# A change to a kernel

A Trainium2 kernel in raw Bass. Each change is traced through the code before it is run; then its result is given, and at the end why.

## The inputs

From the reference program:

~~~python
kernel_name = 'mk_xattn_ffn_d1_seqx_r4_6b61cf'
~~~

The reference program's inputs, by name, type and shape:

~~~text
x: float32 [16, 512, 256]
ctx_1024: float32 [16, 1601, 256]
mask_BxSxS2_ik1: int32 [16, 512, 1601]
L0_xattn_Wq: float32 [256, 256]
L0_xattn_bq: float32 [256]
L0_xattn_Wk: float32 [256, 256]
L0_xattn_bk: float32 [256]
L0_xattn_Wv: float32 [256, 256]
L0_xattn_bv: float32 [256]
L0_xattn_ln_gamma: float32 [256]
L0_xattn_ln_beta: float32 [256]
L0_ffn_wg: float32 [256, 8]
L0_ffn_w1: float32 [8, 256, 1024]
L0_ffn_b1: float32 [8, 1024]
L0_ffn_w2: float32 [8, 1024, 256]
L0_ffn_b2: float32 [8, 256]
~~~

## The kernel

This version passes the check below. Parts that the changes do not touch are left out, as marked.

~~~python
from contextlib import ExitStack
import concourse.bass as bass
from concourse import mybir
ALU = mybir.AluOpType
ACT = mybir.ActivationFunctionType
AX = mybir.AxisListType
F32 = mybir.dt.float32
F32R = mybir.dt.float32r
BF16 = mybir.dt.bfloat16
I32 = mybir.dt.int32
U32 = mybir.dt.uint32
P = 128
NB, SQ, D = 16, 512, 256
SK = 1601
KT = D // P
QT = SQ // P
NT = NB * QT
JF = SK // P
JR = SK - JF * P
JT = JF + 1
PIECES = [(0, 4), (4, 7), (7, 10), (10, JT)]
CH = 512
NC = (SK + CH - 1) // CH
CW = 2 * ((SK + 2 * NC - 1) // (2 * NC))
SKP = NC * CW
EXPERTS, HID = 8, 1024
TOKENS = NB * SQ
CAP = TOKENS // EXPERTS
ROW = D + 4
SCALE = 1.0 / float(D) ** 0.5
EPS = 1e-5
MASKED = -1e30
NOWHERE = 65536.0
FIRST_STEP, LAST_STEP = -QT, NT + QT
class Pipeline:
    def __init__(self, name, first, loop_from, period, loops, last):
        self.name = name
        self.first, self.loop_from, self.period, self.loops, self.last = first, loop_from, period, loops, last
    def run(self, eng, step):
        counts = [eng.alloc_register(f"{self.name}{n}") for n in range(3)]
        for t in range(self.first, self.loop_from):
            step(At(self, t))
        with eng.Fori(0, self.loops) as it:
            for u in range(self.period):
                step(At(self, self.loop_from + u, it, counts))
        for t in range(self.loop_from + self.loops * self.period, self.last + 1):
            step(At(self, t))
class At:
    def __init__(self, pipe, t, it=None, counts=()):
        self.pipe, self.t, self.it, self.counts = pipe, t, it, counts
        self.batch, self.quarter = t // QT, t % QT
    def value(self, f):
        v = f(self.t)
        if self.it is None:
            return v
        by = f(self.t + self.pipe.period) - v
        assert all(f(self.t + n * self.pipe.period) == v + n * by for n in range(self.pipe.loops))
        return v + self.it * by
    def count(self, f):
        v = self.value(f)
        assert not isinstance(v, int) or v > 0, "a wait for nothing"
        return v
    def ahead(self, eng, *fs):
        counts = [self.count(f) for f in fs]
        for n, v in enumerate(counts):
            if not isinstance(v, int):
                eng.reg_mov(self.counts[n], v)
                counts[n] = self.counts[n]
        return counts
ATTENTION = Pipeline("attention", FIRST_STEP, 2 * QT, 2 * QT, NB // 2 - 2, LAST_STEP)
def tile_ok(t):
    return 0 <= t < NT
def batch_ok(b):
    return 0 <= b < NB
def turn_groups(t):
    out = []
# ... lines 77 to 80 left out
    b, r = t // QT + 1, t % QT
    if batch_ok(b):
        out.append(("ctx", b, 2 * r))
    if tile_ok(t - 3):
        out.append(("xn2", t - 3, 0))
    if batch_ok(b):
        out.append(("ctx", b, 2 * r + 1))
        if r == 1:
# ... lines 89 to 92 left out
def small_groups(t):
    out = []
    if tile_ok(t - 2):
        out.append(("value", t - 2))
    if tile_ok(t - 3):
        out.append(("logits", t - 3))
    b, r = t // QT + 1, t % QT
    if batch_ok(b) and r == 2:
        out.append(("keybias", b))
    if batch_ok(b - 2) and r == 3:
        out.append(("places", b - 2))
    return out
SETUP_TURNS = [("setup", 0, n) for n in range(3)]
SPLIT_KINDS = ("probs", "ctx", "qk")
TURNS = SETUP_TURNS + [g for t in range(FIRST_STEP, LAST_STEP + 1) for g in turn_groups(t)]
TURN_NO = {g: n for n, g in enumerate(TURNS)}
SPLITS = {g: n for n, g in enumerate(g for g in TURNS if g[0] in SPLIT_KINDS)}
SETUP_SMALL = [("setup", 0)]
READ_BY_ACT = ("logits",)
SMALLS = SETUP_SMALL + [g for t in range(FIRST_STEP, LAST_STEP + 1) for g in small_groups(t)]
SMALL_NO = {g: n for n, g in enumerate(SMALLS)}
SMALL_READ = {g: n for n, g in enumerate(g for g in SMALLS if g[0] not in READ_BY_ACT)}
def nth(table, group, t0, per=1):
    kind, of, *rest = group
    def f(t):
        shift = (t - t0) // per
        return table[(kind, of + shift, *rest)] + 1
    return f
def attention(nc, dram, keep):
    with ExitStack() as ctx:
        def sb(name, shape, dt=F32):
            return ctx.enter_context(nc.sbuf_tensor(name, shape, dt))
        def sem(name):
            return ctx.enter_context(nc.semaphore(name))
# ... lines 127 to 187 left out
        below = sb("below", [P, QT, EXPERTS])
        gates = sb("gates", [P, QT, EXPERTS])
        gsum = sb("gsum", [P, QT])
        tied = sb("tied", [P, QT, EXPERTS])
        pick = sb("pick", [P, QT])
        onehot = sb("onehot", [P, QT, EXPERTS], BF16)
        added = sb("added", [P, EXPERTS])
        count = sb("count", [P, EXPERTS])
        countb = sb("countb", [P, EXPERTS], BF16)
        placed = sb("placed", [P, QT, EXPERTS])
        place = sb("place", [P, QT])
        base = sb("base", [P, QT])
        over = sb("over", [P, QT])
        slotf = sb("slotf", [P, QT])
        slot = [sb(f"slot{n}", [P, QT], U32) for n in range(2)]
        blank = sb("blank", [P, ROW])
        scores = ctx.enter_context(nc.psum_tensor("scores", [P, NC, CH], F32))
        turn = [ctx.enter_context(nc.psum_tensor(f"turn{n}", [P, CH], F32)) for n in range(2)]
        outp = ctx.enter_context(nc.psum_tensor("outp", [P, CH], F32))
        small = ctx.enter_context(nc.psum_tensor("small", [P, CH], F32))
        S = {}
        for name in ("consts weights_in bcast_in blank_set blanks_out "
                     "turn_full turn_evac turn_low small_full small_read logits_read setup_done "
                     "x_in ctx_in0 ctx_in1 ctx_in2 ctx_in3 mask_in xres_in0 xres_in1 xres_in2 xres_in3 "
                     "scores_full mask_ready max_raw max_full max_neg exp_done sum_inv "
                     "out_full attn_ready ctx_hi_done ctx_lo_done xres_beta "
                     "value_set bn1_set mv1_set var1 rstd1 scaled_set x1_done bn2_set mv2_set var2 rstd2 xn2_done "
                     "bnx_set mvx_set varx rstdx xnorm_done "
                     "best_set below_set gates_done tied_set pick_set onehot_done added_set count_set countb_set "
                     "placed_set place_set base_set over_set part_set slot_ready gsum_set gate_done token_set token_next "
                     "store0 store1 scatter0 scatter1").split():
            S[name] = sem(name)
        MET = (S["consts"], 14)
        store_done = [S["store0"], S["store1"]]
        scatter_done = [S["scatter0"], S["scatter1"]]
        ctx_in_done = [S[f"ctx_in{n}"] for n in range(QT)]
        xres_in = [S[f"xres_in{n}"] for n in range(4)]
        x_v = dram["x"].rearrange("b (i p) d -> b p i d", p=P)
        ctx_v = dram["ctx"]
        mask_v = dram["mask"].rearrange("b (i p) k -> (b i) p k", p=P)
        x_t = dram["x"].rearrange("b (i p) d -> (b i) p d", p=P)
        out_t = dram["out"].rearrange("b (i p) d -> (b i) p d", p=P)
        slots = dram["slots"]
        def piece_keys(q):
            j0, j1 = PIECES[q]
            return slice(j0 * P, min(j1 * P, SK))
        def piece_in(at, eng):
            loads = 2 if at.quarter == QT - 1 else 1
            eng.wait_ge(ctx_in_done[at.quarter], at.count(lambda t: 16 * loads * (t // QT + 2)))
        block = ctx.enter_context(nc.Block())
        @block.sync
        def _(sp):
            def load_piece(nb, q):
                j0, j1 = PIECES[q]
                full = min(j1, JF)
                sp.dma_start(ctx_in[:, j0:full, :], ctx_v[nb, j0 * P:full * P, :].rearrange("(j p) d -> p j d", p=P)) \
                    .then_inc(ctx_in_done[q], 16)
                if j1 == JT:
                    sp.dma_start(ctx_in[0:JR, JF, :], ctx_v[nb, JF * P:SK, :]).then_inc(ctx_in_done[q], 16)
            sp.dma_start(xb[:], x_v[0]).then_inc(S["x_in"], 16)
            load_piece(0, 0)
            for dst, src in ((wq, "wq"), (wk, "wk"), (wv, "wv"), (wg, "wg")):
                sp.dma_start(dst[:], dram[src].rearrange("(k p) n -> p k n", p=P)).then_inc(S["weights_in"], 16)
            for dst, src in ((bq, "bq"), (bk, "bk")):
                sp.dma_start(dst[:], dram[src].rearrange("(k p) -> p k", p=P), allow_slow_non_contiguous=True).then_inc(S["weights_in"], 16)
# ... lines 253 to 256 left out
            def step(at):
                t, b, r = at.t, at.batch, at.quarter
                if tile_ok(t - 3):
                    count, = at.ahead(sp, lambda t: t - 2)
                    sp.wait_ge(*MET)
                    sp.wait_ge(S["x1_done"], count)
                    sp.dma_start(out_t[at.value(lambda t: t - 3)],
                                 row[(t - 3) // QT % 2][:, (t - 3) % QT, 0:D]).then_inc(store_done[(t - 3) // QT % 2], 16)
                if tile_ok(t + 1):
                    if tile_ok(t):
                        count, = at.ahead(sp, lambda t: t + 1)
                        sp.wait_ge(*MET)
                        sp.wait_ge(S["mask_ready"], count)
                    sp.dma_start(mask_in[:], mask_v[at.value(lambda t: t + 1)]).then_inc(S["mask_in"], 16)
                if tile_ok(t):
                    if tile_ok(t - 4):
                        count, = at.ahead(sp, lambda t: t - 3)
                        sp.wait_ge(*MET)
                        sp.wait_ge(S["x1_done"], count)
                    sp.dma_start(xres[t % 4][:], x_t[at.value(lambda t: t)]).then_inc(xres_in[t % 4], 16)
                if t == -1:
                    sp.wait_ge(S["blank_set"], 3)
                    sp.dma_start(slots.rearrange("(p n) w -> p n w", p=P),
                                 blank[:].unsqueeze(1).broadcast_to([P, TOKENS // P, ROW])) \
                        .then_inc(S["blanks_out"], 16)
                nb, q = (t - 2) // QT + 2, (t - 2) % QT
                if 0 < nb < NB:
                    turn_full, ctx_hi_done, ctx_lo_done = at.ahead(sp, nth(TURN_NO, ("ctx", nb - 1, 2 * q + 1), t, QT),
                        lambda t: t + QT - 1,
                        lambda t: t + QT - 1)
                    sp.wait_ge(*MET)
                    sp.wait_ge(S["turn_full"], turn_full)
                    sp.wait_ge(S["ctx_hi_done"], ctx_hi_done)
                    sp.wait_ge(S["ctx_lo_done"], ctx_lo_done)
                    load_piece(at.value(lambda t: (t - 2) // QT + 2), q)
                if 0 < b + 2 < NB and r == 3:
                    count, = at.ahead(sp, nth(TURN_NO, ("xn", b + 1, 1), t, QT))
                    sp.wait_ge(*MET)
                    sp.wait_ge(S["turn_full"], count)
                    sp.dma_start(xb[:], x_v[at.value(lambda t: t // QT + 2)]).then_inc(S["x_in"], 16)
            ATTENTION.run(sp, step)
            for n in range(2):
                sp.wait_ge(store_done[n], 16 * NT // 2)
                sp.wait_ge(scatter_done[n], 16 * NT // 2)
        @block.gpsimd
        def _(pool):
            g = nc.gpsimd
            g.memset(ident[:], 0.0).then_inc(S["consts"], 1)
            g.memset(tri[:], 0.0).then_inc(S["consts"], 1)
            g.memset(ones[:], 1.0).then_inc(S["consts"], 1)
            g.memset(halves[:], -0.5).then_inc(S["consts"], 1)
            for n in range(2):
                g.memset(mask_add[n][:, SK:SKP], MASKED).then_inc(S["consts"], 1)
                for part in (ctxT_hi[n], ctxT_lo[n]):
                    g.memset(part[:, :, SK:SKP].bitcast(F32), 0.0).then_inc(S["consts"], 1)
            g.iota(rank[:], pattern=[[0, QT], [-1, EXPERTS]], base=EXPERTS, channel_multiplier=0,
                   allow_small_or_imprecise_dtypes=True).then_inc(S["consts"], 1)
            g.iota(token[:], pattern=[[P, QT]], base=0, channel_multiplier=1,
                   allow_small_or_imprecise_dtypes=True).then_inc(S["consts"], 1)
            pool.wait_ge(S["consts"], 12)
            g.affine_select(out=ident[:], in_=ident[:], compare_op=ALU.not_equal, fill=1.0, base=0,
                            pattern=[[-1, P]], channel_multiplier=1).then_inc(S["consts"], 1)
            g.affine_select(out=tri[:], in_=tri[:], compare_op=ALU.is_ge, fill=1.0, base=0,
                            pattern=[[-1, P]], channel_multiplier=1).then_inc(S["consts"], 1)
            g.memset(blank[:, 0:D + 3], 0.0).then_inc(S["blank_set"], 1)
            g.memset(blank[:, D + 3:ROW], NOWHERE).then_inc(S["blank_set"], 1)
            g.memset(countb[:], 0.0).then_inc(S["blank_set"], 1)
            pool.wait_ge(S["bcast_in"], 48)
            def low_part(at, b, r):
                j0, j1 = PIECES[r]
                full = min(j1, JF)
                par = b % 2
                pool.wait_ge(S["ctx_hi_done"], at.count(lambda t: t + QT + 1))
                last = g.tensor_tensor(out=ctx_lo[par][:, j0:full, :], in0=ctx_in[:, j0:full, :],
                                       in1=ctx_hi[par][:, j0:full, :].bitcast(F32), op=ALU.subtract)
                if j1 == JT:
                    last = g.tensor_tensor(out=ctx_lo[par][0:JR, JF, :], in0=ctx_in[0:JR, JF, :],
                                           in1=ctx_hi[par][0:JR, JF, :].bitcast(F32), op=ALU.subtract)
                last.then_inc(S["ctx_lo_done"], 1)
            def step(at):
                t, b, r = at.t, at.batch, at.quarter
                if tile_ok(t - 3):
                    pool.wait_ge(S["var2"], at.count(lambda t: t - 2))
                    k = (t - 3) // QT % 2
                    g.tensor_tensor(out=row[k][:, (t - 3) % QT, D + 1:D + 2], in0=ve2[:], in1=halves[:, 0:1],
                                    op=ALU.pow).then_inc(S["rstd2"], 1)
                if tile_ok(t - 2):
                    pool.wait_ge(S["var1"], at.count(lambda t: t - 1))
                    g.tensor_tensor(out=rstd1[:], in0=ve1[:], in1=halves[:, 0:1], op=ALU.pow).then_inc(S["rstd1"], 1)
                if batch_ok(b + 1) and r == 0:
                    pool.wait_ge(S["varx"], at.count(lambda t: t // QT + 2))
                    g.tensor_tensor(out=rstdx[:], in0=vex[:], in1=halves[:], op=ALU.pow).then_inc(S["rstdx"], 1)
                if batch_ok(b - 2) and r == 0:
                    k = b % 2
                    slot_ready, gate_done, token_set = at.ahead(pool, lambda t: t // QT - 1,
                        lambda t: t // QT - 1,
                        lambda t: t // QT - 1)
                    pool.wait_ge(*MET)
                    pool.wait_ge(S["slot_ready"], slot_ready)
                    pool.wait_ge(S["gate_done"], gate_done)
                    pool.wait_ge(S["token_set"], token_set)
                    if b == 2:
                        pool.wait_ge(S["blanks_out"], 16)
                    for i in range(QT):
                        g.indirect_dma_start(
                            out=slots, out_offset=bass.IndirectOffsetOnAxis(ap=slot[k][:, i:i + 1], axis=0),
                            in_=row[k][:, i, :], in_offset=None, bounds_check=TOKENS - 1, oob_is_err=False) \
                            .then_inc(scatter_done[k], 16)
                if batch_ok(b + 1):
                    low_part(at, b + 1, r)
                if tile_ok(t - 1):
                    pool.wait_ge(xres_in[(t - 1) % 4], at.count(lambda t: 16 * ((t - 1) // 4 + 1)))
                    g.tensor_tensor(out=xres[(t - 1) % 4][:], in0=xres[(t - 1) % 4][:], in1=beta_all[:],
                                    op=ALU.add).then_inc(S["xres_beta"], 1)
            ATTENTION.run(pool, step)
        @block.scalar
        def _(act):
            a = nc.scalar
            def evac(at, group, t0, per, out, in_, **kw):
                act.wait_ge(S["turn_full"], at.count(nth(TURN_NO, group, t0, per)))
                a.activation(out, in_, kw.pop("func", ACT.Copy), **kw).then_inc(S["turn_evac"], 1)
            def ctx_high(at, i):
                par = (at.batch + 1) % 2
                g = ("ctx", at.batch + 1, i)
                keys = piece_keys(i // 2)
                evac(at, g, at.t, QT, ctxT_hi[par][:, i % 2, keys], turn[TURN_NO[g] % 2][:, 0:keys.stop - keys.start])
            for n, dst in enumerate((wq_t, wk_t, mqk)):
                act.wait_ge(S["turn_full"], n + 1)
                a.activation(dst[:].rearrange("p k n -> p (k n)"), turn[n % 2][:], ACT.Copy).then_inc(S["turn_evac"], 1)
            def step(at):
                t, b, r = at.t, at.batch, at.quarter
                if tile_ok(t - 1):
                    for c in range(NC):
                        g = ("probs", t - 1, c)
                        bank = turn[TURN_NO[g] % 2]
                        if c < NC - 1:
                            dst, src = probsT_hi[:, 4 * c:4 * c + 4, :].rearrange("p j q -> p (j q)"), bank[:]
                        else:
                            dst, src = probsT_hi[0:JR, JF, :], bank[0:JR, 0:P]
                        evac(at, g, t, 1, dst, src)
# ... lines 397 to 399 left out
                if tile_ok(t):
                    act.wait_ge(S["max_neg"], at.count(lambda t: t + 1))
                    a.activation(probs[:], probs[:], ACT.Exp, bias=negmax[:, t % 2:t % 2 + 1], scale=SCALE,
                                 accum_out=rowsum[:, t % 2:t % 2 + 1]).then_inc(S["exp_done"], 1)
                if batch_ok(b + 1):
                    par = (b + 1) % 2
                    ctx_high(at, 2 * r)
# ... lines 407 to 413 left out
                if tile_ok(t - 3):
                    g = ("xn2", t - 3, 0)
                    evac(at, g, t, 1, xn2T[:].rearrange("p k q -> p (k q)"), turn[TURN_NO[g] % 2][:, 0:KT * P])
                if batch_ok(b + 1):
                    ctx_high(at, 2 * r + 1)
                if tile_ok(t - 1):
# ... lines 420 to 423 left out
                if tile_ok(t - 3):
                    act.wait_ge(S["small_full"], at.count(nth(SMALL_NO, ("logits", t - 3), t)))
                    if (t - 3) % QT == 0 and t - 3 > 0:
                        act.wait_ge(S["below_set"], at.count(lambda t: (t - 3) // QT))
                    a.activation(logits[:, (t - 3) % QT, :], small[:, 0:EXPERTS], ACT.Copy) \
                        .then_inc(S["logits_read"], 1)
                if batch_ok(b + 1):
                    if r == 1:
                        for k in range(KT):
                            g = ("xn", b + 1, k)
                            evac(at, g, t, QT, xnT[:, k, :], turn[TURN_NO[g] % 2][:])
                    if r == 2:
                        for m in range(KT):
                            g = ("qk", b + 1, m)
                            evac(at, g, t, QT, qkT_hi[par][:, m, :], turn[TURN_NO[g] % 2][:],
                                 func=ACT.Identity, bias=qbias[:, m:m + 1])
                if batch_ok(b - 1) and r == 2:
                    act.wait_ge(S["below_set"], at.count(lambda t: t // QT))
                    a.activation(gates[:].rearrange("p i e -> p (i e)"), below[:].rearrange("p i e -> p (i e)"),
# ... lines 443 to 445 left out
        def _(dve):
            v = nc.vector
            TT, TS, STT = v.tensor_tensor, v.tensor_scalar, v.scalar_tensor_tensor
# ... lines 449 to 461 left out
            def low(at, group, t0, per, out, psum, hi, bias=None):
                dve.wait_ge(S["turn_evac"], at.count(nth(TURN_NO, group, t0, per)))
                if bias is None:
                    ins = TT(out=out, in0=psum, in1=hi.bitcast(F32), op=ALU.subtract)
                else:
                    ins = STT(out=out, in0=psum, scalar=bias, in1=hi.bitcast(F32), op0=ALU.add, op1=ALU.subtract)
                ins.then_inc(S["turn_low"], 1)
            def probs_low(at, c):
                t = at.t
                g = ("probs", t - 1, c)
                bank = turn[TURN_NO[g] % 2]
                if c < NC - 1:
                    sl = lambda a: a[:, 4 * c:4 * c + 4, :].rearrange("p j q -> p (j q)")
                    low(at, g, t, 1, sl(probsT_lo), bank[:], sl(probsT_hi))
                else:
                    low(at, g, t, 1, probsT_lo[0:JR, JF, :], bank[0:JR, 0:P], probsT_hi[0:JR, JF, :])
            def mask_prep(at):
                dve.wait_ge(S["mask_in"], at.count(lambda t: 16 * (t + 2)))
                TS(mask_add[(at.t + 1) % 2][:, 0:SK], mask_in[:], 0.0, MASKED, ALU.is_equal, ALU.mult) \
                    .then_inc(S["mask_ready"], 1)
            def ctx_low(at, i):
                par = (at.batch + 1) % 2
                g = ("ctx", at.batch + 1, i)
                keys = piece_keys(i // 2)
                low(at, g, at.t, QT, ctxT_lo[par][:, i % 2, keys], turn[TURN_NO[g] % 2][:, 0:keys.stop - keys.start],
                    ctxT_hi[par][:, i % 2, keys])
            def step(at):
                t, b, r = at.t, at.batch, at.quarter
                if tile_ok(t - 1):
                    dve.wait_ge(S["exp_done"], at.count(lambda t: t))
                    v.reciprocal(rsum[:, (t - 1) % 2:(t - 1) % 2 + 1], rowsum[:, (t - 1) % 2:(t - 1) % 2 + 1]) \
                        .then_inc(S["sum_inv"], 1)
                    probs_low(at, 0)
                if tile_ok(t - 3):
                    k, i = (t - 3) // QT % 2, (t - 3) % QT
                    x1 = row[k][:, i, 0:D]
                    dve.wait_ge(S["rstd1"], at.count(lambda t: t - 2))
                    dve.wait_ge(S["xres_beta"], at.count(lambda t: t - 2))
                    dve.wait_ge(S["scaled_set"], at.count(lambda t: t - 2))
                    if i == 0 and (t - 3) // QT >= 2:
                        dve.wait_ge(store_done[k], at.count(lambda t: 16 * QT * ((t - 3) // QT // 2)))
                        dve.wait_ge(scatter_done[k], at.count(lambda t: 16 * QT * ((t - 3) // QT // 2)))
                    STT(out=x1, in0=scaled[:], scalar=rstd1[:], in1=xres[(t - 3) % 4][:],
                        op0=ALU.mult, op1=ALU.add).then_inc(S["x1_done"], 1)
                if tile_ok(t - 1):
                    probs_low(at, 1)
                if tile_ok(t - 3):
                    dve.wait_ge(S["x1_done"], at.count(lambda t: t - 2))
                    v.bn_stats(bn2[:], x1).then_inc(S["bn2_set"], 1)
                if tile_ok(t - 1):
                    probs_low(at, 2)
                if tile_ok(t - 3):
                    bn2_set, = at.ahead(dve, lambda t: t - 2)
                    dve.wait_ge(*MET)
                    dve.wait_ge(S["bn2_set"], bn2_set)
                    v.bn_aggr(mv2[:], bn2[:]).then_inc(S["mv2_set"], 1)
                if tile_ok(t - 1):
                    probs_low(at, 3)
                if tile_ok(t - 3):
                    dve.wait_ge(S["mv2_set"], at.count(lambda t: t - 2))
                    v.tensor_scalar_add(ve2[:], mv2[:, 1:2], EPS).then_inc(S["var2"], 1)
                    v.tensor_copy(row[k][:, i, D:D + 1], mv2[:, 0:1])
                if tile_ok(t):
                    o = t % 2
                    scores_full, mask_ready = at.ahead(dve, lambda t: t + 1,
                        lambda t: t + 1)
                    dve.wait_ge(*MET)
                    dve.wait_ge(S["scores_full"], scores_full)
                    dve.wait_ge(S["mask_ready"], mask_ready)
                    v.tensor_tensor_reduce(out=probs[:].rearrange("p (c w) -> p c w", c=NC), in0=scores[:, :, 0:CW],
                                           in1=mask_add[o][:].rearrange("p (c w) -> p c w", c=NC), scale=1.0,
                                           scalar=-3e38, op0=ALU.add, op1=ALU.max,
# ... lines 534 to 548 left out
                if tile_ok(t + 1):
                    mask_prep(at)
                if batch_ok(b + 1):
                    ctx_low(at, 2 * r)
                if tile_ok(t - 2):
# ... lines 554 to 556 left out
                    v.bn_stats(bn1[:], value[:]).then_inc(S["bn1_set"], 1)
                    count, = at.ahead(dve, lambda t: t - 1)
                    dve.wait_ge(*MET)
                    dve.wait_ge(S["bn1_set"], count)
                    v.bn_aggr(mv1[:], bn1[:]).then_inc(S["mv1_set"], 1)
                    dve.wait_ge(S["mv1_set"], at.count(lambda t: t - 1))
                    v.tensor_scalar_add(ve1[:], mv1[:, 1:2], EPS).then_inc(S["var1"], 1)
                    STT(out=scaled[:], in0=value[:], scalar=mv1[:, 0:1], in1=gamma_all[:],
                        op0=ALU.subtract, op1=ALU.mult).then_inc(S["scaled_set"], 1)
                if batch_ok(b + 1):
                    ctx_low(at, 2 * r + 1)
                    par = (b + 1) % 2
                    if r == 0:
# ... lines 570 to 572 left out
                        last.then_inc(S["bnx_set"], 1)
                        count, = at.ahead(dve, lambda t: t // QT + 2)
                        dve.wait_ge(*MET)
                        dve.wait_ge(S["bnx_set"], count)
                        for i in range(QT):
# ... lines 578 to 581 left out
                    if r == 1:
# ... lines 583 to 586 left out
                        last.then_inc(S["xnorm_done"], 1)
                if batch_ok(b + 1):
                    if r == 2:
                        for m in range(KT):
# ... lines 591 to 594 left out
                        TS(kb16[par][:], small[:, 16:16 + QT], bqk[:], SCALE, ALU.add, ALU.mult) \
                            .then_inc(S["small_read"], 1)
                if batch_ok(b - 1) and r == 2:
                    router(at)
                if batch_ok(b - 1) and r == 3:
                    places(at)
            nbatch = lambda t: t // QT
            def router(at):
# ... lines 603 to 615 left out
                if at.batch - 1 > 0:
                    dve.wait_ge(S["token_next"], at.count(lambda t: t // QT - 1))
                v.tensor_copy(row[k][:, :, D + 3], token[:]).then_inc(S["token_set"], 1)
                dve.wait_ge(S["token_set"], at.count(nbatch))
                v.tensor_scalar_add(token[:], token[:], float(SQ)).then_inc(S["token_next"], 1)
            def places(at):
# ... lines 622 to 639 left out
                dve.wait_ge(S["part_set"], at.count(nbatch))
                TT(out=slot[k][:], in0=slotf[:], in1=over[:], op=ALU.add).then_inc(S["slot_ready"], 1)
                dve.wait_ge(S["gates_done"], at.count(nbatch))
                v.tensor_reduce(gsum[:], gates[:], AX.X, ALU.add).then_inc(S["gsum_set"], 1)
                dve.wait_ge(S["gsum_set"], at.count(nbatch))
                v.reciprocal(row[k][:, :, D + 2], gsum[:]).then_inc(S["gate_done"], 1)
            ATTENTION.run(dve, step)
        @block.tensor
        def _(pe):
            mm = nc.tensor.matmul
            def turn_bank(at, group, t0, per):
                n = TURN_NO[group]
                before = TURNS[n - 2]
                def shifted(table):
                    def f(t):
                        kind, of, *rest = group
                        return table(TURNS[TURN_NO[(kind, of + (t - t0) // per, *rest)] - 2])
                    return f
                if before[0] in SPLIT_KINDS:
                    pe.wait_ge(S["turn_low"], at.count(shifted(lambda g: SPLITS[g] + 1)))
                else:
                    pe.wait_ge(S["turn_evac"], at.count(shifted(lambda g: TURN_NO[g] + 1)))
                return turn[n % 2]
            def small_free(at, group, t0, per=1):
                before = SMALLS[SMALL_NO[group] - 1]
                def prior(t):
                    g = SMALLS[nth(SMALL_NO, group, t0, per)(t) - 2]
                    assert g[0] == before[0]
                    return g[1] + 1 if g[0] in READ_BY_ACT else SMALL_READ[g] + 1
                pe.wait_ge(S["logits_read" if before[0] in READ_BY_ACT else "small_read"], at.count(prior))
            def three(out, w_hi, w_lo, m_hi, m_lo, first, last):
                mm(out, w_hi, m_hi, start=first, stop=False)
                mm(out, w_hi, m_lo, start=False, stop=False)
                return mm(out, w_lo, m_hi, start=False, stop=last)
# ... lines 674 to 697 left out
            def score_chunk(at, c):
                t, b, r = at.t, at.batch, at.quarter
                par = b % 2
                if c == 0:
                    if tile_ok(t - 1):
                        pe.wait_ge(S["max_raw"], at.count(lambda t: t))
                    if r == 0:
                        pe.wait_ge(S["turn_low"], at.count(nth(SPLITS, ("qk", b, 1), t, QT)))
                if r == 0 and c == NC - 1:
                    pe.wait_ge(S["turn_low"], at.count(nth(SPLITS, ("ctx", b, 2 * c + 1), t, QT)))
                sl = slice(c * CW, c * CW + CW)
# ... lines 709 to 714 left out
            def probs_turn(at, c):
                t = at.t
                if c == 0:
                    pe.wait_ge(S["exp_done"], at.count(lambda t: t))
                bank = turn_bank(at, ("probs", t - 1, c), t, 1)
                for j in range(4 * c, min(4 * c + 4, JT)):
                    n = P if j < JF else JR
                    o = (j - 4 * c) * P
                    last = nc.tensor.transpose(bank[0:n, o:o + P], probs[:, j * P:j * P + n], ident[:])
                last.then_inc(S["turn_full"], 1)
            def attend(at, j0, j1):
# ... lines 726 to 732 left out
                for j in range(j0, j1):
                    n = P if j < JF else JR
                    if j % 4 == 0:
                        pe.wait_ge(S["turn_low"], at.count(nth(SPLITS, ("probs", t - 1, j // 4), t)))
# ... lines 737 to 740 left out
            def ctx_turn(at, i):
                bank = turn_bank(at, ("ctx", at.batch + 1, i), at.t, QT)
                k, (j0, j1) = i % 2, PIECES[i // 2]
                for j in range(j0, j1):
                    n = P if j < JF else JR
                    o = (j - j0) * P
                    last = nc.tensor.transpose(bank[:, o:o + n], ctx_in[0:n, j, k * P:k * P + P], ident[0:n, 0:n])
                last.then_inc(S["turn_full"], 1)
            def step(at):
# ... lines 750 to 763 left out
                if tile_ok(t - 1):
                    attend(at, 4, 6)
                if batch_ok(b + 1):
                    piece_in(at, pe)
                    ctx_turn(at, 2 * r)
# ... lines 769 to 782 left out
                if tile_ok(t - 1):
                    attend(at, 8, 10)
                if batch_ok(b + 1):
                    ctx_turn(at, 2 * r + 1)
                if tile_ok(t - 1):
                    attend(at, 10, JT)
                if tile_ok(t - 3):
# ... lines 790 to 793 left out
                    last.then_inc(S["small_full"], 1)
                if batch_ok(b + 1):
                    if r == 1:
                        pe.wait_ge(S["xnorm_done"], at.count(lambda t: t // QT + 2))
# ... lines 798 to 803 left out
                    if r == 2:
# ... lines 805 to 816 left out
                        last.then_inc(S["small_full"], 1)
                if batch_ok(b - 1) and r == 3:
                    pe.wait_ge(S["onehot_done"], at.count(lambda t: t // QT))
                    if b - 1 > 0:
# ... lines 821 to 831 left out
LAG = 2
HB = HID // P
SG = 512
GROUPS = CAP // SG
ST = SG // P
UNITS = EXPERTS * GROUPS * HB
PER = GROUPS * HB
EXPERT_PIPE = Pipeline("experts", -HB, PER, PER, EXPERTS - 2, UNITS + LAG + 1)
def experts(nc, dram, keep):
    with ExitStack() as ctx:
        def sb(name, shape, dt=F32):
            return ctx.enter_context(nc.sbuf_tensor(name, shape, dt))
        def sem(name):
            return ctx.enter_context(nc.semaphore(name))
# ... lines 846 to 866 left out
        hps = [ctx.enter_context(nc.psum_tensor(f"hps{n}", [P, SG], F32)) for n in range(2)]
        xps = [ctx.enter_context(nc.psum_tensor(f"xps{n}", [P, SG], F32)) for n in range(KT)]
        acc = [ctx.enter_context(nc.psum_tensor(f"acc{n}", [P, SG], F32)) for n in range(ST)]
        S = {}
        for name in ("w1_arrived w2_arrived b1_in b2_in b1_full b1_set rows_in0 rows_in1 xn_set token_of_set "
                     "w1_hi_set w1_lo_set w2_hi_set w2_lo_set x_turned x_hi x_lo hid_full hid_set hid_hi_set hid_lo_set "
                     "hid_used base_set result_set out0 out1").split():
            S[name] = sem("e_" + name)
        MET = (S["b1_in"], 16)
# ... lines 876 to 882 left out
        group_ok = lambda g: 0 <= g < EXPERTS * GROUPS
        refresh_ok = lambda n: n >= -HB and n // HB % 2 == 1 and 0 <= n // PER + 1 < EXPERTS
        refreshed = lambda n: (n // PER + 1) * HB + n % HB + 1
        block = ctx.enter_context(nc.Block())
        @block.sync
        def _(sp):
            def load(at, dst, src, arrived, used, e_of):
                if e_of(at.t) > 0:
                    count, = at.ahead(sp, lambda n: HB * e_of(n))
                    sp.wait_ge(*MET)
                    sp.wait_ge(used, count)
                sp.dma_start(dst[:], src[at.value(e_of)]).then_inc(arrived, 16)
            def load_rows(at, g_of):
                g = g_of(at.t)
                if g >= 2:
                    count, = at.ahead(sp, lambda n: ST * (g_of(n) - 1))
                    sp.wait_ge(*MET)
                    sp.wait_ge(S["base_set"], count)
                sp.dma_start(rows[g % 2][:], slots_v[at.value(g_of)]).then_inc(rows_in[g % 2], 16)
            def step(at):
                n = at.t
                g, hb = n // HB, n % HB
                if n == -HB:
                    load_rows(at, lambda n: 0)
                    sp.dma_start(b1_in[:], dram["b1"].rearrange("e (h p) -> (e h) p", p=P)).then_inc(S["b1_in"], 16)
                    load(at, w1_in, w1_v, S["w1_arrived"], S["w1_lo_set"], lambda n: 0)
                    load(at, w2_in, w2_v, S["w2_arrived"], S["w2_lo_set"], lambda n: 0)
                    sp.dma_start(b2_all[:], dram["b2"].partition_broadcast(P)).then_inc(S["b2_in"], 16)
                new_expert = n >= 0 and n // PER + 1 < EXPERTS
                if new_expert and n % PER == 0:
                    load(at, w1_in, w1_v, S["w1_arrived"], S["w1_lo_set"], lambda n: n // PER + 1)
                if hb == 2 and group_ok(g + 2):
                    load_rows(at, lambda n: n // HB + 2)
                if new_expert and n % PER == LAG:
                    load(at, w2_in, w2_v, S["w2_arrived"], S["w2_lo_set"], lambda n: n // PER + 1)
            EXPERT_PIPE.run(sp, step)
            for n in range(2):
                sp.wait_ge(out_done[n], 16 * ST * EXPERTS * GROUPS // 2)
        @block.gpsimd
        def _(pool):
            g_ = nc.gpsimd
            def step(at):
                n = at.t
                grp, hb = n // HB, n % HB
                if refresh_ok(n):
                    blk = slice(hb * P, hb * P + P)
                    pool.wait_ge(S["w1_hi_set"], at.count(refreshed))
                    g_.tensor_tensor(out=w1_lo[:, :, blk], in0=w1_in[:, :, blk], in1=w1_hi[:, :, blk].bitcast(F32),
                                     op=ALU.subtract).then_inc(S["w1_lo_set"], 1)
                if refresh_ok(n - LAG):
                    b2 = (n - LAG) % HB
                    pool.wait_ge(S["w2_hi_set"], at.count(lambda n: refreshed(n - LAG)))
                    g_.tensor_tensor(out=w2_lo[:, b2, :], in0=w2_in[:, b2, :], in1=w2_hi[:, b2, :].bitcast(F32),
                                     op=ALU.subtract).then_inc(S["w2_lo_set"], 1)
                if group_ok(grp - 1) and hb in (LAG, LAG + 1):
                    k = (grp - 1) % 2
                    for s in ((0, 1), (2, 3))[hb - LAG]:
                        count, = at.ahead(pool, lambda n: ST * (n // HB - 1) + s + 1)
                        pool.wait_ge(*MET)
                        pool.wait_ge(S["result_set"], count)
                        g_.indirect_dma_start(
                            out=out_rows, out_offset=bass.IndirectOffsetOnAxis(ap=token_of[k][:, s:s + 1], axis=0),
                            in_=result[k][:, s, :], in_offset=None, bounds_check=TOKENS - 1, oob_is_err=False) \
                            .then_inc(out_done[k], 16)
            EXPERT_PIPE.run(pool, step)
        @block.scalar
        def _(act):
            a = nc.scalar
            def step(at):
                n = at.t
                grp, hb = n // HB, n % HB
                if group_ok(grp + 1) and hb >= HB - KT:
                    k = hb - (HB - KT)
                    act.wait_ge(S["x_turned"], at.count(lambda n: KT * (n // HB + 1) + k + 1))
                    a.activation(xT_hi[(grp + 1) % 2][:, k, :], xps[k][:], ACT.Copy).then_inc(S["x_hi"], 1)
                if unit_ok(n):
                    act.wait_ge(S["hid_set"], at.count(lambda n: n + 1))
                    a.activation(hid_hi[n % 4][:], hid[n % 4][:], ACT.Copy).then_inc(S["hid_hi_set"], 1)
                if refresh_ok(n):
                    blk = slice(hb * P, hb * P + P)
                    act.wait_ge(S["w1_arrived"], at.count(lambda n: 16 * (n // PER + 2)))
                    if n >= 0:
                        act.wait_ge(S["hid_full"], at.count(lambda n: n + 1))
                    a.activation(w1_hi[:, :, blk], w1_in[:, :, blk], ACT.Copy).then_inc(S["w1_hi_set"], 1)
                if refresh_ok(n - LAG):
                    b2 = (n - LAG) % HB
                    act.wait_ge(S["w2_arrived"], at.count(lambda n: 16 * ((n - LAG) // PER + 2)))
                    if n - LAG >= 0:
                        act.wait_ge(S["hid_used"], at.count(lambda n: n - LAG + 1))
                    a.activation(w2_hi[:, b2, :], w2_in[:, b2, :], ACT.Copy).then_inc(S["w2_hi_set"], 1)
            EXPERT_PIPE.run(act, step)
        @block.vector
        def _(dve):
            v = nc.vector
            TT, TS, STT = v.tensor_tensor, v.tensor_scalar, v.scalar_tensor_tensor
            dve.wait_ge(S["b1_full"], 1)
            v.tensor_copy(b1_t[:], xps[0][:, 0:EXPERTS * HB]).then_inc(S["b1_set"], 1)
            dve.wait_ge(S["b1_set"], 1)
            def step(at):
                n = at.t
                grp, hb = n // HB, n % HB
                if group_ok(grp - 1) and hb == LAG:
                    k = (grp - 1) % 2
                    dve.wait_ge(S["token_of_set"], at.count(lambda n: 2 * (n // HB)))
                    dve.wait_ge(S["base_set"], at.count(lambda n: ST * (n // HB)))
                    dve.wait_ge(S["hid_used"], at.count(lambda n: n // HB * HB))
                    for s in range(ST):
                        STT(out=result[k][:, s, :], in0=acc[s][:, 0:D], scalar=gate_of[k][:, s:s + 1],
                            in1=base[k][:, s, :], op0=ALU.mult, op1=ALU.add).then_inc(S["result_set"], 1)
                if group_ok(grp + 1) and hb >= HB - KT:
                    k = hb - (HB - KT)
                    dve.wait_ge(S["x_hi"], at.count(lambda n: KT * (n // HB + 1) + k + 1))
                    TT(out=xT_lo[(grp + 1) % 2][:, k, :], in0=xps[k][:], in1=xT_hi[(grp + 1) % 2][:, k, :].bitcast(F32),
                       op=ALU.subtract).then_inc(S["x_lo"], 1)
                if unit_ok(n):
                    dve.wait_ge(S["hid_full"], at.count(lambda n: n + 1))
                    col = at.value(lambda n: n // PER * HB + n % HB)
                    if n >= 4:
                        dve.wait_ge(S["hid_used"], at.count(lambda n: n - 3))
                    TS(hid[n % 4][:], hps[n % 2][:], b1_t[:, bass.ds(col, 1)], 0.0, ALU.add, ALU.max) \
                        .then_inc(S["hid_set"], 1)
                if unit_ok(n - 1):
                    dve.wait_ge(S["hid_hi_set"], at.count(lambda n: n))
                    j = (n - 1) % 4
                    TT(out=hid_lo[j][:], in0=hid[j][:], in1=hid_hi[j][:].bitcast(F32), op=ALU.subtract) \
                        .then_inc(S["hid_lo_set"], 1)
                k = grp % 2
                if group_ok(grp) and hb < 2:
                    if n == 0:
                        dve.wait_ge(S["b2_in"], 16)
                    if hb == 0:
                        if grp >= 2:
                            dve.wait_ge(out_done[k], at.count(lambda n: 16 * ST * (n // HB // 2)))
                        v.tensor_copy(token_of[k][:], rows[k][:, :, D + 3]).then_inc(S["token_of_set"], 1)
                        v.tensor_copy(gate_of[k][:], rows[k][:, :, D + 2]).then_inc(S["token_of_set"], 1)
                    e = at.value(lambda n: n // PER)
                    for s in ((0, 1), (2, 3))[hb]:
                        STT(out=base[k][:, s, :], in0=b2_all[:, bass.ds(e, 1), :].rearrange("p o d -> p (o d)"),
                            scalar=rows[k][:, s, D + 2:D + 3], in1=rows[k][:, s, 0:D],
                            op0=ALU.mult, op1=ALU.add).then_inc(S["base_set"], 1)
                if group_ok(grp + 1) and hb == HB - KT - 3:
                    k = (grp + 1) % 2
                    dve.wait_ge(rows_in[k], at.count(lambda n: 16 * ((n // HB + 1) // 2 + 1)))
                    if grp >= 0:
                        dve.wait_ge(S["x_turned"], at.count(lambda n: KT * (n // HB + 1)))
                    for i in range(ST):
                        last = TS(xn[:, i, :], rows[k][:, i, 0:D], rows[k][:, i, D:D + 1],
                                  rows[k][:, i, D + 1:D + 2], ALU.subtract, ALU.mult)
                    last.then_inc(S["xn_set"], 1)
            EXPERT_PIPE.run(dve, step)
        @block.tensor
        def _(pe):
            mm = nc.tensor.matmul
            def three(out, w_hi, w_lo, m_hi, m_lo, first, last):
                mm(out, w_hi, m_hi, start=first, stop=False)
                mm(out, w_hi, m_lo, start=False, stop=False)
                return mm(out, w_lo, m_hi, start=False, stop=last)
            pe.wait_ge(S["b1_in"], 16)
            nc.tensor.transpose(xps[0][:, 0:EXPERTS * HB], b1_in[:], ident[0:EXPERTS * HB, 0:EXPERTS * HB]) \
                .then_inc(S["b1_full"], 1)
            pe.wait_ge(S["b1_set"], 1)
            def step(at):
                n = at.t
                grp, hb = n // HB, n % HB
                if unit_ok(n):
                    if hb == 0:
                        pe.wait_ge(S["x_lo"], at.count(lambda n: KT * (n // HB + 1)))
                    if grp % 2 == 0:
                        pe.wait_ge(S["w1_lo_set"], at.count(lambda n: n // PER * HB + n % HB + 1))
                    if n >= 2:
                        pe.wait_ge(S["hid_set"], at.count(lambda n: n - 1))
                    blk = slice(hb * P, hb * P + P)
                    for k in range(KT):
                        last = three(hps[n % 2][:], w1_hi[:, k, blk], w1_lo[:, k, blk],
                                     xT_hi[grp % 2][:, k, :], xT_lo[grp % 2][:, k, :], k == 0, k == KT - 1)
                    last.then_inc(S["hid_full"], 1)
                if group_ok(grp + 1) and HB - KT - 1 <= hb < HB - 1:
                    k = hb - (HB - KT - 1)
                    if k == 0:
                        pe.wait_ge(S["xn_set"], at.count(lambda n: n // HB + 2))
                        if grp >= 0:
                            pe.wait_ge(S["x_lo"], at.count(lambda n: KT * (n // HB + 1)))
                    for i in range(ST):
                        last = nc.tensor.transpose(xps[k][:, i * P:i * P + P], xn[:, i, k * P:k * P + P], ident[:])
                    last.then_inc(S["x_turned"], 1)
                u = n - LAG
                if unit_ok(u):
                    ub = u % HB
                    if u // HB % 2 == 0:
                        pe.wait_ge(S["w2_lo_set"], at.count(lambda n: (n - LAG) // PER * HB + (n - LAG) % HB + 1))
                    pe.wait_ge(S["hid_lo_set"], at.count(lambda n: n - LAG + 1))
                    for s in range(ST):
                        if ub == 0 and u >= HB:
                            pe.wait_ge(S["result_set"], at.count(lambda n: ST * ((n - LAG) // HB - 1) + s + 1))
                        q = slice(s * P, s * P + P)
                        last = three(acc[s][:, 0:D], hid_hi[u % 4][:, q], hid_lo[u % 4][:, q],
                                     w2_hi[:, ub, :], w2_lo[:, ub, :], ub == 0, ub == HB - 1)
                    last.then_inc(S["hid_used"], 1)
            EXPERT_PIPE.run(pe, step)
def build(nc, x, ctx_in, mask, wq, bq, wk, bk, wv, bv, gamma, beta, wg, w1, b1, w2, b2, out):
    dram = dict(x=x, ctx=ctx_in, mask=mask, wq=wq, bq=bq, wk=wk, bk=bk, wv=wv, bv=bv, gamma=gamma, beta=beta,
                wg=wg, w1=w1, b1=b1, w2=w2, b2=b2, out=out,
                slots=nc.dram_tensor("slots", [TOKENS, ROW], F32, kind="Internal").ap())
    with nc.sbuf_tensor("ident", [P, P], F32) as ident:
        keep = {"ident": ident}
        attention(nc, dram, keep)
        experts(nc, dram, keep)
_INS = ["x", "ctx_1024", "mask_BxSxS2_ik1", "L0_xattn_Wq", "L0_xattn_bq", "L0_xattn_Wk", "L0_xattn_bk",
        "L0_xattn_Wv", "L0_xattn_bv", "L0_xattn_ln_gamma", "L0_xattn_ln_beta", "L0_ffn_wg", "L0_ffn_w1",
        "L0_ffn_b1", "L0_ffn_w2", "L0_ffn_b2"]
def kernel(**inputs):
# ... lines 1094 to 1098 left out
    for name in _INS:
        a = _np.ascontiguousarray(inputs[name])
        arrays[f"in_{name}"] = a
        args.append(nc.dram_tensor(f"in_{name}", a.shape, mybir.dt.from_np(a.dtype), kind="ExternalInput").ap())
    out = nc.dram_tensor("out", (NB, SQ, D), F32, kind="ExternalOutput").ap()
# ... lines 1104 to 1107 left out
~~~

## The check

Each version is built for the chip and then run in the instruction-level simulator with its race detector on. The run must end, and the outputs must be finite and agree with the reference within bounds. A version can fail by a data race, a semaphore race, a deadlock, NaN or inf, wrong values, a read of memory that it has not written, or a refusal by the build. The simulator fills memory that was never written with NaN and refuses most reads of bytes that still belong to an earlier tile.

## Change 1, to the kernel above

~~~diff
--- before.py
+++ after.py
@@ -215,11 +215,11 @@
                      "bnx_set mvx_set varx rstdx xnorm_done "
                      "best_set below_set gates_done tied_set pick_set onehot_done added_set count_set countb_set "
                      "placed_set place_set base_set over_set part_set slot_ready gsum_set gate_done token_set token_next "
-                     "store0 store1 scatter0 scatter1").split():
+                     "store0 store1 scatter0 scatter1 scatter2 scatter3").split():
             S[name] = sem(name)
         MET = (S["consts"], 14)
         store_done = [S["store0"], S["store1"]]
-        scatter_done = [S["scatter0"], S["scatter1"]]
+        scatter_done = [S[f"scatter{n}"] for n in range(QT)]
         ctx_in_done = [S[f"ctx_in{n}"] for n in range(QT)]
         xres_in = [S[f"xres_in{n}"] for n in range(4)]
         x_v = dram["x"].rearrange("b (i p) d -> b p i d", p=P)
@@ -297,7 +297,8 @@
             ATTENTION.run(sp, step)
             for n in range(2):
                 sp.wait_ge(store_done[n], 16 * NT // 2)
-                sp.wait_ge(scatter_done[n], 16 * NT // 2)
+            for i in range(QT):
+                sp.wait_ge(scatter_done[i], 16 * NB)
         @block.gpsimd
         def _(pool):
             g = nc.gpsimd
@@ -346,22 +347,22 @@
                 if batch_ok(b + 1) and r == 0:
                     pool.wait_ge(S["varx"], at.count(lambda t: t // QT + 2))
                     g.tensor_tensor(out=rstdx[:], in0=vex[:], in1=halves[:], op=ALU.pow).then_inc(S["rstdx"], 1)
-                if batch_ok(b - 2) and r == 0:
+                if batch_ok(b - 2):
                     k = b % 2
-                    slot_ready, gate_done, token_set = at.ahead(pool, lambda t: t // QT - 1,
-                        lambda t: t // QT - 1,
-                        lambda t: t // QT - 1)
-                    pool.wait_ge(*MET)
-                    pool.wait_ge(S["slot_ready"], slot_ready)
-                    pool.wait_ge(S["gate_done"], gate_done)
-                    pool.wait_ge(S["token_set"], token_set)
-                    if b == 2:
+                    if r == 0:
+                        slot_ready, gate_done, token_set = at.ahead(
+                            pool, lambda t: t // QT - 1, lambda t: t // QT - 1, lambda t: t // QT - 1)
+                        pool.wait_ge(*MET)
+                        pool.wait_ge(S["slot_ready"], slot_ready)
+                        pool.wait_ge(S["gate_done"], gate_done)
+                        pool.wait_ge(S["token_set"], token_set)
+                    if t == 2 * QT:
                         pool.wait_ge(S["blanks_out"], 16)
-                    for i in range(QT):
+                    for i in range(QT) if b - 2 == NB - 1 else [r]:
                         g.indirect_dma_start(
                             out=slots, out_offset=bass.IndirectOffsetOnAxis(ap=slot[k][:, i:i + 1], axis=0),
                             in_=row[k][:, i, :], in_offset=None, bounds_check=TOKENS - 1, oob_is_err=False) \
-                            .then_inc(scatter_done[k], 16)
+                            .then_inc(scatter_done[i], 16)
                 if batch_ok(b + 1):
                     low_part(at, b + 1, r)
                 if tile_ok(t - 1):
@@ -498,9 +499,10 @@
                     dve.wait_ge(S["rstd1"], at.count(lambda t: t - 2))
                     dve.wait_ge(S["xres_beta"], at.count(lambda t: t - 2))
                     dve.wait_ge(S["scaled_set"], at.count(lambda t: t - 2))
-                    if i == 0 and (t - 3) // QT >= 2:
-                        dve.wait_ge(store_done[k], at.count(lambda t: 16 * QT * ((t - 3) // QT // 2)))
-                        dve.wait_ge(scatter_done[k], at.count(lambda t: 16 * QT * ((t - 3) // QT // 2)))
+                    if (t - 3) // QT >= 2:
+                        dve.wait_ge(scatter_done[i], at.count(lambda t: 16 * ((t - 3) // QT - 1)))
+                        if i == 0:
+                            dve.wait_ge(store_done[k], at.count(lambda t: 16 * QT * ((t - 3) // QT // 2)))
                     STT(out=x1, in0=scaled[:], scalar=rstd1[:], in1=xres[(t - 3) % 4][:],
                         op0=ALU.mult, op1=ALU.add).then_inc(S["x1_done"], 1)
                 if tile_ok(t - 1):
~~~

### Trace

1. The diff, hunk by hunk.
- Semaphore list: adds `scatter2` and `scatter3`. `scatter_done` goes from two entries (by row buffer `k`) to four (by tile index `i`).
- SP tail: `store_done` still waits 16·64/2 = 512 for each of two. A new loop waits `16 * NB` = 256 on each of four `scatter_done[i]`.
- Pool step: the scatters of batch b-2 move from all four at r == 0 to one per step (`[r]`), except for the last batch, which issues all. The waits on slot_ready, gate_done and token_set stay at r == 0. The `blanks_out` wait is keyed on `t == 2 * QT`. The increment goes to `scatter_done[i]`. The DMA reads `slot[k][:, i:i+1]` and `row[k][:, i, :]`.
- DVE step: the guard before the `x1` write loses `i == 0` on the scatter part. It now waits `scatter_done[i]` for `16 * ((t - 3) // QT - 1)` at every tile of batch 2 or later, and `store_done[k]` only at i == 0.

2. Semaphore space and names. The list held 74 names and now holds 76, plus whatever the block uses. The Trainium skill's overview gives 256 hardware semaphores per NeuronCore, of which some are reserved. `S[f"scatter{n}"]` for n = 0..3 matches the new names, so this is closed.

3. Do the totals at the tail add up? Batches 0..14 are scattered at b = 2..16, one tile at each r. Batch 15 has b = 17, and LAST_STEP = 64 + 4 = 68 leaves only t = 68 (r = 0). There `b - 2 == NB - 1` issues all four. Each `scatter_done[i]` therefore gets 16 increments of 16 = 256, equal to the wait, and the tail does not hang. The loop covers t = 8..55 and is built from t = 8..15 (b = 2, 3), so the last-batch branch is never inside it.

4. Are the r == 0 waits enough for the scatters at r = 1, 2, 3? Pool executes r == 0 first in the same stream, and slot_ready, gate_done and token_set cover all four tiles of the batch. The `blanks_out` wait at t = 8 precedes the first scatter. Both hold.

5. Can one `scatter_done[i]` be met by increments of a wrong batch? Batches B-2 and B-1 now share the semaphore. Where DVE does wait, for batch B at step 4B+i+3, it wants 16(B-1), that is batches 0..B-2. Batch B-1's tile i is issued at Pool step 4B+4+i. That Pool step opens with `wait_ge(S["var2"], t - 2)`, whose increment DVE makes in its own step 4B+4+i, after the wait in question. At t = 67, tile 64 does not exist, but Pool step 66 already waited for var2 = 64, which DVE makes after its wait for tile 63. So no later batch can fill a count that DVE is waiting on, wherever the wait is emitted.

6. Where is the DVE wait emitted? The test `if (t - 3) // QT >= 2` is Python, evaluated on `at.t`. `Pipeline.run` unrolls t = -4..7, then traces a loop body once for t = 8..15 and runs it 6 times, then unrolls t = 56..68. Body positions:
- t = 8: tile 5, batch 1, i = 1: test false, no wait.
- t = 9: tile 6, batch 1, i = 2: false.
- t = 10: tile 7, batch 1, i = 3: false.
- t = 11..14: tiles 8..11, batch 2, i = 0..3: waits emitted, first-trip value 16.
- t = 15: tile 12, batch 3, i = 0: wait emitted, 32 on the first trip.

The old code needed waits only at i == 0, positions t = 11 and 15, both true. The new code needs them at positions 8, 9 and 10 too, from the second trip on.

7. Second trip: position u = 0 stands for t = 16, tile 13, batch 3, i = 1, k = 3 % 2 = 1. The body has no `scatter_done[1]` wait there. Same for t = 17 (tile 14) and t = 18 (tile 15). Later trips give batches 5, 7, 9 and 11 at i = 1, 2, 3. Batch 13 falls at t = 56..58, which is unrolled with the test true, so it is guarded.

8. Does some other wait order the overwrite? At t = 16 DVE executes `STT(out=x1, ...)` with `x1 = row[1][:, 1, 0:D]`. The earlier reader is the scatter of batch 1, tile 1, `in_=row[1][:, 1, :]`, issued at Pool step 4·3+1 = 13. Its completion is `scatter_done[1]` = 32.
- DVE's previous wait on `scatter_done[1]` was at t = 12, for 16: batch 0 only.
- The wait at t = 15 is on `scatter_done[0]`, a different tile's DMA.
- DVE's `rstd1` wait at t = 16 is for 14, reached at Pool step 15. This shows the scatter was issued, not finished: Pool's `pow` does not wait for the DMA.
- `xres_beta` is likewise a Pool compute increment, and `scaled_set` is DVE's own.
- `store_done[1]` at t = 15 covers SP's output stores, not the scatter.

The skill's DMA page says the ordering an author has is the completion semaphore at its full increment. Nothing printed waits for it before this write. `scatter_done[1]` is next waited on by DVE at t = 20, for 48, after the overwrite.

9. Consequences for the other writers. Pool's `rstd2` write of column D+1 and DVE's column-D copy follow the same `x1` write, so they inherit the missing order at these tiles. At t = 18 `router` copies `token` into `row[k][:, :, D + 3]`, and at t = 19 `places` writes `slot[k]`. They used to be covered by the i == 0 wait on all four scatters, and the `router` copy now lacks it for i = 1..3 of odd batches. Parts of `router` and `places` are left out, but the t = 16 overwrite comes earlier in DVE's stream and does not depend on them.

10. Could the build object or the run hang first? `at.count` at the emitted positions is affine: eight steps add two batches, hence 32, and the assertion holds. First values are 16 and 32, both positive. No wait demands an increment that depends on it: the scatter of batch B-2 tile i is issued at Pool step 4B+i, before DVE step 4B+i+3 needs it.

11. Weighing. The totals, the shared counts and the r == 0 waits hold. The guard is dropped by the loop body for tiles i = 1..3 of batches 3, 5, 7, 9 and 11, so DVE overwrites `row[1]` with no order against the scatter DMA still entitled to read it. That lack of order exists on every schedule, and wrong slot rows would only follow from an unlucky one. The forecast is a data race, first between the `x1` write of tile 13 and the scatter of batch 1, tile 1.

Verdict before the run: it fails with a data race (chance of passing: 4 in 100).

### Result

The version failed with a data race.

~~~text
RaceCondition: Single-core race (core 0)
WRITE(row1) without proper synchronization with prior op READ(row1) that updates scatter1 to 32, but this WRITE only waited on scatter1 >= 16. The prior op is SDMA packets on SWDGE queue 0 (qPoolDynamic) engines 0,1,2,3,4,5,6,7,8,9,10,11,12,13,14,15 (#5 on engine 0).
Prior Instruction I-866 :  PL DMACopy out=[dt.float32@slots_set:[[260, 8192], [1, 260]]] in=[dt.float32@row1_set+260:[[1040, 128], [1, 260]], dt.uint32@slot1_set+1:[[4, 128], [1, 1]], R[Pool_val_8191_864]] queue=qPoolDynamic mode=Copy oob_is_err=False cce_op=AluOpType.bypass single_packet=False ant_dge_precooked=False  update:S[scatter1]+=16
Current Instruction I-2403 : DVE TensorScalarPtr wait:S[scaled_set]>=R[DVE_tmp_2398] out=[dt.float32@row1_set+260:[[1040, 128], [1, 256]]] in=[dt.float32@scaled_set:[[256, 128], [1, 256]], dt.float32@rstd1_set:[[1, 128], [1, 1]], dt.float32@xres1_set:[[256, 128], [1, 256]]] op0=AluOpType.mult reverse0=False op1=AluOpType.add reverse1=False apply_transpose=False is_tensor_scalar_addr=False is_scalar_tensor_tensor=True is_tensor_tensor_scan=False negate_second_output=False  update:S[x1_done]++1
~~~

## Trying a fix

Steps 6 to 8 already found this: the body traced at t = 8 drops DVE's `scatter_done[1]` wait for tile 13, hence `scatter1` at 16 instead of 32 before `row1` is written. Starting the loop at t = 16 makes every body position pass the test, without a wait for zero.

~~~diff
--- before.py
+++ after.py
@@ -68,5 +68,5 @@
                 counts[n] = self.counts[n]
         return counts
-ATTENTION = Pipeline("attention", FIRST_STEP, 2 * QT, 2 * QT, NB // 2 - 2, LAST_STEP)
+ATTENTION = Pipeline("attention", FIRST_STEP, 4 * QT, 2 * QT, NB // 2 - 3, LAST_STEP)
 def tile_ok(t):
     return 0 <= t < NT
~~~

The loop now runs five trips over t = 16..55, and its body starts at tile 13 of batch 3, so all eight positions emit the scatter wait, from 32 upward. Steps 8..15 are unrolled exactly and still omit the wait for batch 1. The four waits also precede `router` and `places`. The new risks are a left-out count that is zero in an unrolled step and the larger program; existing period assertions only cover a shorter range, so a pass is likely. Chance of passing: 89 in 100.

The patched version passed the check.

The run confirms that the fault is cured and that the totals and shared counts hold over five trips; it was not run on a chip. The scatters are still issued one per step, except the last batch's four, which change 1 itself issues together at t = 68, and each tile index still has its own count. The price is steps 8..15 written out, so a longer program. The test `(t - 3) // QT >= 2` could be mended instead, by emitting the wait throughout the body; it would start from zero at t = 8, which no run tested.

## Why change 1 failed

The Trainium skill's DMA page gives the deciding rule: the full completion count shows that a DMA's data has moved and an intermediate value does not, so a compute engine's write over its source is ordered once it comes after that count, and here nothing else ordered it. Before the change the `i == 0` wait at t = 11 and 15, both true on the first trip, covered all four tiles of a row buffer. A chip lacks that order too, so wrong slot rows are possible (not run).

The trace in hindsight. The forecast was right for the right cause. Step 6 decided it, by evaluating the guard at each traced position; steps 7 and 8 gave the exact pair and both counts. One overstatement: step 9's lack of cover "for i = 1..3 of odd batches" can hold at most for batches 3, 5, 7, 9 and 11, since batches 13 and 15 are unrolled with the wait present. Step 9's `router` and `places` claims rest partly on left-out lines, and the message does not name them. The patched version changes only where the loop starts and its trips, and passes, which bears out steps 3, 4 and 5 as well.

To carry over. When a Python guard inside a loop body that is traced once changes, for instance by losing a condition such as `i == 0`, evaluate it at every traced position and then ask what the later trips need there: a wait whose guard is false at a traced position is missing there on every trip. Check also that each overwrite of a DMA's source by a compute engine is still ordered after that DMA's full completion count.
